# A change to a kernel

A Trainium2 kernel in Tile. Each change is traced through the code before it is run; then its result is given, and at the end why.

## The inputs

The reference program's inputs, by name, type and shape:

~~~text
x: float32 [4, 1024, 512]
ctx_768: float32 [4, 1024, 384]
L0_xattn_Wq: float32 [512, 1024]
L0_xattn_Wk: float32 [384, 1024]
L0_xattn_Wv: float32 [384, 1024]
L0_xattn_Wo: float32 [1024, 512]
L0_xattn_bo: float32 [512]
L0_xattn_gamma: float32 [512]
L0_xattn_beta: float32 [512]
L1_xattn_norm_w: float32 [512]
L1_xattn_wq: float32 [512, 512]
L1_xattn_wkv: float32 [384, 1024]
L1_xattn_wout: float32 [512, 512]
~~~

## The kernel

This version passes the check below. Lines that stand in the diff are not repeated here, as marked.

~~~python
from collections import deque
from contextlib import ExitStack
import numpy as np
import concourse.bass as bass
import concourse.tile as tile
from concourse import mybir
from concourse._compat import with_exitstack
from concourse.masks import make_identity
F32 = mybir.dt.float32
AF = mybir.ActivationFunctionType
ALU = mybir.AluOpType
AX = mybir.AxisListType
P = 128
S = 1024
NT = S // P
DQ = 512
NQ = DQ // P
DC = 384
NC_ = DC // P
H = 16
HD0 = 64
INNER = H * HD0
NPAIR = INNER // P
HD1 = 32
NGRP = DQ // P
FH = DQ // 2
EPS = 1e-5
EPS_L2 = 1e-12
class Units:
# ... lines 30 to 35 stand in the diff
        return sum(c for c, _ in self.todo)
# ... lines 37 to 51 stand in the diff
    x, c = a["x"], a["ctx_768"]
# ... lines 53 to 66 stand in the diff
        if turn[0]:
            nc.scalar.copy(dst, src)
        else:
# ... lines 70 to 75 stand in the diff
    for i, n in enumerate(("gamma", "beta", "norm_w")):
        nc.scalar.dma_start(cols[:, i, :], a[n])
    bo = const.tile([P, DQ], F32, name="bo")
    nc.scalar.dma_start(bo, a["bo"].partition_broadcast(P))
    cos = const.tile([P, NT, HD1], F32, name="cos")
    nc.scalar.dma_start(cos, a["cos"])
    sin = const.tile([P, NT, HD1], F32, name="sin")
    nc.scalar.dma_start(sin, a["sin"])
    def rsqrt(o, v):
        nc.gpsimd.tensor_tensor(o, v, nhalf[:, : v.shape[1]], ALU.pow)
    def context_units(b, ct):
        raws = {}
        def load(h):
            for t in range(4 * h, 4 * h + 4):
                raws[t] = sb.tile([P, DC], F32, tag="row", bufs=5, name=f"c_{b}_{t}")
                nc.sync.dma_start(raws[t], c[b, t * P : (t + 1) * P, :])
        def turn_over(h, k):
            if k == 0:
                ct.append(sb.tile([P, NC_, 512], F32, tag="ctxT", bufs=2, name=f"cT_{b}_{h}"))
            pp = bank(f"ptc_{b}_{h}_{k}")
            for t in range(4):
                nc.tensor.transpose(pp[:, t * P : (t + 1) * P], raws[4 * h + t][:, k * P : (k + 1) * P], ident)
            evac(ct[h][:, k, :], pp)
        res = []
        for h in range(2):
            res.append((0.0, lambda h=h: load(h)))
            res += [(0.45, lambda h=h, k=k: turn_over(h, k)) for k in range(NC_)]
        return res
    def norm_units(b, layer, hT, rows):
        got = {}
        def stats(h):
            src = rows(h)
            rs = sb.tile([P, 4], F32, tag="rs", bufs=2, name=f"rs{layer}_{b}_{h}")
            xn = []
            if layer == 0:
                mv = sb.tile([P, 4, 2], F32, tag="mv", bufs=2, name=f"mv_{b}_{h}")
                for t in range(4):
                    st = sb.tile([P, 6], F32, tag="st", bufs=2, name=f"st_{b}_{h}_{t}")
                    nc.vector.bn_stats(st, src[t])
                    nc.vector.bn_aggr(mv[:, t, :], st)
                ve = sb.tile([P, 4], F32, tag="ve", bufs=2, name=f"ve_{b}_{h}")
                nc.gpsimd.tensor_scalar(ve, mv[:, :, 1], 1.0, EPS, ALU.mult, ALU.add)
                rsqrt(rs, ve)
                for t in range(4):
                    nc.vector.tensor_scalar(
                        src[t], src[t], mv[:, t, 0:1], rs[:, t : t + 1], ALU.subtract, ALU.mult
                    )
                xn = src
            else:
                ss = sb.tile([P, 4], F32, tag="ve", bufs=2, name=f"ss_{b}_{h}")
                for t in range(4):
                    xn.append(sb.tile([P, DQ], F32, tag="row", bufs=5, name=f"xn_{b}_{h}_{t}"))
                    nc.scalar.activation(xn[t], src[t], AF.Square, accum_out=ss[:, t : t + 1])
                ms = sb.tile([P, 4], F32, tag="ms", bufs=2, name=f"ms_{b}_{h}")
                nc.gpsimd.tensor_scalar(ms, ss, 1.0 / DQ, EPS, ALU.mult, ALU.add)
                rsqrt(rs, ms)
                for t in range(4):
                    nc.vector.tensor_scalar_mul(xn[t], src[t], rs[:, t : t + 1])
            got[h] = xn
        def turn_over(h, k):
            if k == 0:
                hT.append(sb.tile([P, NQ, 512], F32, tag="hT", bufs=2, name=f"hT{layer}_{b}_{h}"))
            pp = bank(f"pth{layer}_{b}_{h}_{k}")
            for t in range(4):
                nc.tensor.transpose(pp[:, t * P : (t + 1) * P], got[h][t][:, k * P : (k + 1) * P], ident)
            if layer == 0:
                nc.scalar.activation(
                    hT[h][:, k, :], pp, AF.Identity, bias=cols[:, 1, k : k + 1], scale=cols[:, 0, k : k + 1]
                )
            else:
                nc.vector.tensor_scalar_mul(hT[h][:, k, :], pp, cols[:, 2, k : k + 1])
        return [
            [(0.0, lambda h=h: stats(h))] + [(0.45, lambda h=h, k=k: turn_over(h, k)) for k in range(NQ)]
            for h in range(2)
        ]
    def load_rows(b):
        def rows(h):
            res = []
            for t in range(4 * h, 4 * h + 4):
                r = sb.tile([P, DQ], F32, tag="row", bufs=5, name=f"xr_{b}_{t}")
                nc.sync.dma_start(r, x[b, t * P : (t + 1) * P, :])
                res.append(r)
            return res
        return rows
    def load_x(b, xt):
        for t in range(NT):
            xt.append(sb.tile([P, DQ], F32, tag="x", bufs=8, name=f"x_{b}_{t}"))
            nc.sync.dma_start(xt[t], x[b, t * P : (t + 1) * P, :])
            nc.gpsimd.tensor_add(xt[t], xt[t], bo)
    def add_units(xt, lhs, w, name, cs, then=None):
        n = len(cs)
        def one(t, i, pp=[None]):
            if i == 0:
                pp[0] = bank(f"{name}_{t}")
            nc.tensor.matmul(
                pp[0], lhs(cs[i])[:, t * P : (t + 1) * P], w(cs[i]), start=i == 0, stop=i == n - 1
            )
            if i == n - 1:
                nc.vector.tensor_add(xt[t], xt[t], pp[0])
                if then is not None:
                    then(t)
        return [[(0.86, lambda t=t, i=i: one(t, i)) for i in range(n)] for t in range(NT)]
    def pair_load(b, p):
        w = sb.tile([P, NQ + 2 * NC_, P], F32, tag="wpair", bufs=2, name=f"w_{b}_{p}")
        f = slice(p * P, (p + 1) * P)
        nc.sync.dma_start(w[:, :NQ, :], a["Wq"][:, f].rearrange("(n p) m -> p n m", p=P))
        nc.sync.dma_start(w[:, NQ : NQ + NC_, :], a["Wk"][:, f].rearrange("(n p) m -> p n m", p=P))
        nc.sync.dma_start(w[:, NQ + NC_ :, :], a["Wv"][:, f].rearrange("(n p) m -> p n m", p=P))
        return w
    def pair_units(b, p, w, hT, ct, res):
# ... lines 186 to 207 stand in the diff
            if t == 3:
                evac(res["v"][:, 4 * h : 4 * h + 4, :].rearrange("p t f -> p (t f)"), st["pp"])
        return (
            [(0.86, lambda h=h, k=k: project("kT", ct, NQ, NC_, h, k)) for h in range(2) for k in range(NC_)]
            + [(0.86, lambda h=h, k=k: project("qT", hT, 0, NQ, h, k)) for h in range(2) for k in range(NQ)]
            + [(0.66, lambda h=h, t=t: values(h, t)) for h in range(2) for t in range(4)]
        )
    BQ = 2
    r = [slice(j * HD0, (j + 1) * HD0) for j in range(2)]
    class Attention0:
        def __init__(self, b, units):
            self.b, self.u = b, units
            self.turned = None
            self.blocks = deque()
# ... lines 222 to 228 stand in the diff
                        sc[j][:, kb * 512 : (kb + 1) * 512],
                        pr["qT"][r[j], i * P : (i + 1) * P],
                        pr["kT"][r[j], kb * 512 : (kb + 1) * 512],
                        start=True,
                        stop=True,
                    )
            return sc
        def step(self, p, i, pr, us):
            n = f"{self.b}_{p}_{i}"
            sc = self.scores(p, i, pr)
            m = sb.tile([P, 2], F32, tag="m", bufs=3, name=f"m_{n}")
            l = sb.tile([P, 2], F32, tag="l", bufs=3, name=f"l_{n}")
            li = sb.tile([P, 2], F32, tag="li", bufs=3, name=f"li_{n}")
            e = [sb.tile([P, S], F32, tag="e", bufs=4, name=f"e0_{n}_{j}") for j in range(2)]
            def top(j):
                nc.vector.tensor_reduce(m[:, j : j + 1], sc[j], AX.X, ALU.max, negate=True)
# ... lines 245 to 266 stand in the diff
                HD0**-0.5,
                0.0,
                ALU.mult,
# ... lines 270 to 300 stand in the diff
                if i % BQ == BQ - 1:
                    self.blocks.append((p, i // BQ, pr))
                self.turned = None
        def product(self):
            p, q, pr = self.blocks.popleft()
# ... lines 306 to 333 stand in the diff
        f0, f1 = half * FH, (half + 1) * FH
        wk = sb.tile([P, NC_, 2, FH], F32, tag="wkv", bufs=1, name=f"wkv_{half}")
        for i in range(2):
            nc.sync.dma_start(
                wk[:, :, i, :], a["wkv"][:, i * DQ + f0 : i * DQ + f1].rearrange("(n p) m -> p n m", p=P)
            )
# ... lines 340 to 346 stand in the diff
            return ap.rearrange("p (t h d) -> p t h d", t=TH, d=HD1)
        def spread(ap):
            return ap.unsqueeze(2).to_broadcast([P, TH, FH // HD1, ap.shape[2]])
        def project(t0, i):
            if i == 0:
                tiles[t0] = [bank(f"{name}_p{t0}")]
            pp = tiles[t0][0]
            t = t0 + i
            for k in range(nk):
                nc.tensor.matmul(
                    pp[:, i * FH : (i + 1) * FH],
                    src[t // 4][:, k, (t % 4) * P : (t % 4 + 1) * P],
                    w(k),
                    start=k == 0,
                    stop=k == nk - 1,
# ... lines 362 to 425 stand in the diff
                    st["pp"][:, i * FH : (i + 1) * FH],
                    ct[t // 4][:, k, (t % 4) * P : (t % 4 + 1) * P],
                    wk[:, k, 1, :],
                    start=k == 0,
# ... lines 430 to 507 stand in the diff
        return w
    def flat(lists):
# ... lines 510 to 544 stand in the diff
            elif p % 2 == 0:
                if p == 2:
                    load_x(b, xt)
                i = p // 2 - 1
                wo[i] = wo_load(a["Wo"], i, f"wo0_{b}_{i}")
                outs = add_units(
                    xt,
                    lambda n: pairs[n]["vals"],
                    lambda n, i=i: wo[i][:, n % 2, :],
                    f"po0_{b}_{i}",
                    (p - 2, p - 1),
                )
# ... lines 557 to 621 stand in the diff
    work.add(tail)
    work.drain()
def _rope_tables():
    inv_freq = 1.0 / 10000.0 ** (np.arange(0, HD1, 2, dtype=np.float32) / HD1)
    freqs = np.einsum("i,j->ij", np.arange(S, dtype=np.float32), inv_freq)
    emb = np.concatenate([freqs, freqs], axis=-1)
    cos, sin = np.cos(emb).astype(np.float32), np.sin(emb).astype(np.float32)
    sin[:, : HD1 // 2] *= -1
    return [np.ascontiguousarray(v.reshape(NT, P, HD1).transpose(1, 0, 2)) for v in (cos, sin)]
def kernel(**inputs):
    import concourse.bacc as bacc
    from concourse.bass_utils import run_bass_kernel_spmd as run
    def by_feature(v):
        return np.ascontiguousarray(np.asarray(v).reshape(NQ, P).T)
    L0, L1 = "L0_xattn_", "L1_xattn_"
    given = {n: np.ascontiguousarray(inputs[n]) for n in ("x", "ctx_768")}
    given |= {n: np.ascontiguousarray(inputs[L0 + n]) for n in ("Wq", "Wk", "Wv", "Wo", "bo")}
    given |= {n: by_feature(inputs[L0 + n]) for n in ("gamma", "beta")}
    given |= {n: np.ascontiguousarray(inputs[L1 + n]) for n in ("wq", "wkv", "wout")}
    given["norm_w"] = by_feature(inputs[L1 + "norm_w"])
    given["cos"], given["sin"] = _rope_tables()
    nc = bacc.Bacc("TRN2", target_bir_lowering=False, num_devices=1)
    arrays = {f"in_{n}_dram": v for n, v in given.items()}
    aps = {n: nc.dram_tensor(f"in_{n}_dram", v.shape, F32, kind="ExternalInput").ap() for n, v in given.items()}
    out = nc.dram_tensor("out_0_dram", given["x"].shape, F32, kind="ExternalOutput").ap()
    with tile.TileContext(nc) as tc:
        xattn_kernel(tc, aps, out)
    r = run(nc, [arrays], core_ids=[0])
    return r.results[0]["out_0_dram"]
~~~

## The check

Each version is built for the chip and then run in the instruction-level simulator with its race detector on. The run must end, and the outputs must be finite and agree with the reference within bounds. A version can fail by a data race, a semaphore race, a deadlock, NaN or inf, wrong values, a read of memory that it has not written, or a refusal by the build. The simulator fills memory that was never written with NaN and refuses most reads of bytes that still belong to an earlier tile. Tile gives a tile its slot at its first write; tiles of one tag take their slots in the order in which the code first writes them, while other ready work may be reordered; a deadlock over slots is found when the kernel is built.

## Change 1, to the kernel above

~~~diff
--- before.py
+++ after.py
@@ -30,6 +30,7 @@
     def __init__(self):
         self.todo = deque()
         self.owed = 0.0
+        self.done = 0
     def add(self, units):
         self.todo.extend(units)
     def total(self):
@@ -37,15 +38,32 @@
     def fill(self, us):
         self.owed += us
         while self.todo and self.owed > 0:
-            c, f = self.todo.popleft()
-            f()
-            self.owed -= c
+            self.owed -= self.one()
         if not self.todo:
             self.owed = min(self.owed, 0.0)
+    def one(self):
+        c, f = self.todo.popleft()
+        f()
+        self.done += 1
+        return c
+    def end(self):
+        return self.done + len(self.todo)
+    def until(self, end):
+        while self.done < end:
+            self.owed -= self.one()
     def drain(self):
-        while self.todo:
-            self.todo.popleft()[1]()
+        self.until(self.end())
         self.owed = 0.0
+def weave(chains, lag):
+    res = []
+    for i in range(len(chains) + lag):
+        if i < len(chains):
+            res += chains[i][0]
+        if 0 < i <= len(chains):
+            res += chains[i - 1][1]
+        if i >= lag:
+            res += chains[i - lag][2]
+    return res
 @with_exitstack
 def xattn_kernel(ctx: ExitStack, tc: tile.TileContext, a: dict, out: bass.AP):
     nc = tc.nc
@@ -53,14 +71,15 @@
     B = x.shape[0]
     const = ctx.enter_context(tc.tile_pool(name="const", bufs=1))
     sb = ctx.enter_context(tc.tile_pool(name="sb", bufs=2))
-    ps_s = ctx.enter_context(tc.tile_pool(name="ps_s", bufs=2, space=bass.MemoryType.PSUM))
-    ps_t = ctx.enter_context(tc.tile_pool(name="ps_t", bufs=2, space=bass.MemoryType.PSUM))
-    ps_f = ctx.enter_context(tc.tile_pool(name="ps_f", bufs=2, space=bass.MemoryType.PSUM))
+    ps_s = ctx.enter_context(tc.tile_pool(name="ps_s", bufs=3, space=bass.MemoryType.PSUM))
+    ps_f = ctx.enter_context(tc.tile_pool(name="ps_f", bufs=1, space=bass.MemoryType.PSUM))
     ctx.enter_context(tc.manual_schedule())
+    def score(name, shape=(P, S)):
+        return ps_s.tile(list(shape), F32, tag="s", name=name)
+    which = {"n": 0, "one": False}
     def bank(name):
-        return ps_f.tile([P, 512], F32, tag="f", name=name)
-    def tbank(name):
-        return ps_t.tile([P, 512], F32, tag="t", name=name)
+        which["n"] = 1 if which["one"] else which["n"] ^ 1
+        return ps_f.tile([P, 512], F32, tag=f"f{which['n']}", name=name)
     turn = [0]
     def evac(dst, src):
         turn[0] ^= 1
@@ -70,6 +89,8 @@
             nc.vector.tensor_copy(dst, src)
     ident = const.tile([P, P], F32, name="ident")
     make_identity(nc, ident)
+    ones = const.tile([P, HD1], F32, name="ones")
+    nc.gpsimd.memset(ones, 1.0)
     nhalf = const.tile([P, 16], F32, name="nhalf")
     nc.gpsimd.memset(nhalf, -0.5)
     cols = const.tile([P, 3, NQ], F32, name="cols")
@@ -186,22 +207,22 @@
         n = f"{b}_{p}"
         def project(what, src, w0, nk, h, k, st={}):
             if h == 0 and k == 0:
-                res[what] = sb.tile([P, S], F32, tag="qk", bufs=6, name=f"{what}0_{n}")
+                res[what] = sb.tile([P, S], F32, tag="qk", bufs=8, name=f"{what}0_{n}")
             if k == 0:
                 st["pp"] = bank(f"p{what}0_{n}_{h}")
-            nc.tensor.matmul(st["pp"], w[:, w0 + k, :], src[h][:, k, :], start=k == 0, stop=k == nk - 1)
+            nc.tensor.matmul(st["pp"], w()[:, w0 + k, :], src[h][:, k, :], start=k == 0, stop=k == nk - 1)
             if k == nk - 1:
                 evac(res[what][:, h * 512 : (h + 1) * 512], st["pp"])
         def values(h, t, st={}):
             if h == 0 and t == 0:
-                res["v"] = sb.tile([P, NT, P], F32, tag="v", bufs=2, name=f"v0_{n}")
+                res["v"] = sb.tile([P, NT, P], F32, tag="v", bufs=3, name=f"v0_{n}")
             if t == 0:
                 st["pp"] = bank(f"pv0_{n}_{h}")
             for k in range(NC_):
                 nc.tensor.matmul(
                     st["pp"][:, t * P : (t + 1) * P],
                     ct[h][:, k, t * P : (t + 1) * P],
-                    w[:, NQ + NC_ + k, :],
+                    w()[:, NQ + NC_ + k, :],
                     start=k == 0,
                     stop=k == NC_ - 1,
                 )
@@ -222,7 +243,7 @@
             self.e, self.rb, self.eT = {}, {}, {}
         def scores(self, p, i, pr):
             n = f"{self.b}_{p}_{i}"
-            sc = [ps_s.tile([P, S], F32, tag="s", name=f"s0_{n}_{j}") for j in range(2)]
+            sc = [score(f"s0_{n}_{j}") for j in range(2)]
             for kb in range(2):
                 for j in range(2):
                     nc.tensor.matmul(
@@ -245,22 +266,21 @@
             def exp(j):
                 nc.scalar.activation(e[j], sc[j], AF.Exp, bias=m[:, j : j + 1], accum_out=l[:, j : j + 1])
             top(0)
-            self.turn_over(0, 0)
-            self.turn_over(0, 1)
+            self.turn_over(0)
             exp(0)
             top(1)
-            self.u.fill(us * 0.4)
-            self.turn_over(1, 0)
+            self.turned_evac(0)
+            self.u.fill(us * 0.5)
             exp(1)
-            self.u.fill(us * 0.4)
-            self.turn_over(1, 1)
+            self.turn_over(1)
+            self.turned_evac(1)
             whole = bool(self.blocks)
             self.turned_over()
-            self.u.fill(us * 0.2)
+            self.u.fill(us * 0.5)
             if whole:
                 self.product()
             nc.vector.reciprocal(li, l)
-            rb = sb.tile([P, P], F32, tag="rb", bufs=4, name=f"rb_{n}")
+            rb = sb.tile([P, P], F32, tag="rb", bufs=3, name=f"rb_{n}")
             nc.gpsimd.tensor_scalar(
                 rb.rearrange("p (j d) -> p j d", j=2),
                 li.unsqueeze(2).to_broadcast([P, 2, HD0]),
@@ -270,31 +290,29 @@
                 ALU.add,
             )
             self.turned = (p, i, pr, e, rb)
-        def turn_over(self, j, g):
+        def turn_over(self, j):
             if self.turned is None:
                 return
             p, i, pr, e, rb = self.turned
             key = (p, i // BQ)
-            if (j, g) == (0, 0) and i % BQ == 0:
+            if j == 0 and i % BQ == 0:
                 self.eT[key] = [
                     sb.tile([P, NT, BQ * P], F32, tag="big", bufs=4, name=f"eT_{self.b}_{p}_{i}_{jj}")
                     for jj in range(2)
                 ]
                 self.rb[key] = []
-            if (j, g) == (0, 0):
+            if j == 0:
                 self.rb[key].append(rb)
-            pp = tbank(f"pe_{self.b}_{p}_{i}_{j}_{g}")
-            for k in range(4):
-                nc.tensor.transpose(
-                    pp[:, k * P : (k + 1) * P], e[j][:, (4 * g + k) * P : (4 * g + k + 1) * P], ident
-                )
-            i0 = i % BQ
-            to = self.eT[key][j][:, 4 * g : 4 * g + 4, i0 * P : (i0 + 1) * P]
-            of = pp.rearrange("p (k q) -> p k q", q=P)
-            if g == 0:
-                nc.scalar.copy(to, of)
-            else:
-                nc.vector.tensor_copy(to, of)
+            pp = score(f"pe_{self.b}_{p}_{i}_{j}", (P, NT, P))
+            for k in range(NT):
+                nc.tensor.transpose(pp[:, k, :], e[j][:, k * P : (k + 1) * P], ident)
+            to = self.eT[key][j][:, :, i % BQ * P : (i % BQ + 1) * P]
+            self.pp = (to, pp)
+            nc.scalar.copy(to[:, :4], pp[:, :4])
+        def turned_evac(self, j):
+            if self.turned is not None:
+                to, pp = self.pp
+                nc.vector.tensor_copy(to[:, 4:], pp[:, 4:])
         def turned_over(self):
             if self.turned is not None:
                 p, i, pr, _, _ = self.turned
@@ -306,28 +324,27 @@
             n = f"{self.b}_{p}_{q}"
             eT = self.eT.pop((p, q))
             W = BQ * P
-            rT = tbank(f"rT_{n}")
+            av = bank(f"av_{n}")
             for k, rb in enumerate(self.rb.pop((p, q))):
-                nc.tensor.transpose(rT[:, k * P : (k + 1) * P], rb, ident)
-            rs = sb.tile([P, W], F32, tag="rTs", bufs=2, name=f"rTs_{n}")
-            nc.scalar.copy(rs, rT[:, :W])
-            av = bank(f"av_{n}")
+                nc.tensor.transpose(av[:, W + k * P : W + (k + 1) * P], rb, ident)
             for k in range(NT):
                 for j in range(2):
                     nc.tensor.matmul(
                         av[r[j], :W], pr["v"][:, k, r[j]], eT[j][:, k, :], start=k == 0, stop=k == NT - 1
                     )
             if q == 0:
-                pr["vals"] = sb.tile([P, S], F32, tag="vals", bufs=6, name=f"vals0_{self.b}_{p}")
-            nc.vector.tensor_mul(pr["vals"][:, q * W : (q + 1) * W], av[:, :W], rs)
-        def finish(self):
+                pr["vals"] = sb.tile([P, S], F32, tag="vals", bufs=5, name=f"vals0_{self.b}_{p}")
+            o = pr["vals"][:, q * W : (q + 1) * W]
+            nc.scalar.copy(o, av[:, W:])
+            nc.vector.tensor_mul(o, av[:, :W], o)
+        def finish(self, us):
             for j in range(2):
-                for g in range(2):
-                    self.turn_over(j, g)
-                    self.u.fill(0.9)
+                self.turn_over(j)
+                self.turned_evac(j)
+                self.u.fill(us * 0.25)
             self.turned_over()
             while self.blocks:
-                self.u.fill(1.8)
+                self.u.fill(us * 0.25)
                 self.product()
     TH = 2
     def half_load(half):
@@ -340,7 +357,7 @@
         wq = sb.tile([P, NQ, FH], F32, tag="wpair", bufs=2, name=f"wq1_{half}")
         nc.sync.dma_start(wq, a["wq"][:, f0:f1].rearrange("(n p) m -> p n m", p=P))
         return wk, wq
-    def rotated_units(dst, src, nk, w, name):
+    def rotated_chains(dst, src, nk, w, name):
         hd, nh = HD1 // 2, TH * FH // HD1
         tiles = {}
         def heads(ap):
@@ -362,64 +379,51 @@
                 )
             if i < TH - 1:
                 return
+            sq = sb.tile([P, TH * FH], F32, tag="sq", bufs=1, name=f"{name}_q{t0}")
+            nc.scalar.activation(sq, pp, AF.Square)
             c_, s_ = cos[:, t0 : t0 + TH, :], sin[:, t0 : t0 + TH, :]
-            t1 = sb.tile([P, TH * FH], F32, tag="t1", bufs=2, name=f"{name}_a{t0}")
-            t2 = sb.tile([P, TH * FH], F32, tag="t2", bufs=2, name=f"{name}_b{t0}")
+            t1 = sb.tile([P, TH * FH], F32, tag="t1", bufs=3, name=f"{name}_a{t0}")
+            t2 = sb.tile([P, TH * FH], F32, tag="t2", bufs=1, name=f"{name}_b{t0}")
             nc.vector.tensor_mul(heads(t1), heads(pp), spread(c_))
             nc.vector.tensor_mul(heads(t2)[:, :, :, :hd], heads(pp)[:, :, :, hd:], spread(s_[:, :, :hd]))
             nc.vector.tensor_mul(heads(t2)[:, :, :, hd:], heads(pp)[:, :, :, :hd], spread(s_[:, :, hd:]))
             nc.gpsimd.tensor_add(t1, t1, t2)
-            nc.gpsimd.tensor_mul(t2, t1, t1)
-            tiles[t0] = [t1, t2]
-        def lengths(t0):
-            t1, t2 = tiles[t0]
             ss = sb.tile([P, nh], F32, tag="ss", bufs=2, name=f"{name}_s{t0}")
-            nc.vector.tensor_reduce(ss, t2.rearrange("p (h d) -> p h d", d=HD1), AX.X, ALU.add)
+            nc.vector.tensor_reduce(ss, sq.rearrange("p (h d) -> p h d", d=HD1), AX.X, ALU.add)
             sm = sb.tile([P, nh], F32, tag="sm", bufs=2, name=f"{name}_m{t0}")
             nc.gpsimd.tensor_scalar_max(sm, ss, EPS_L2 * EPS_L2)
             ri = sb.tile([P, nh], F32, tag="ri", bufs=2, name=f"{name}_r{t0}")
             rsqrt(ri, sm)
-            nc.gpsimd.tensor_mul(
-                t2.rearrange("p (h d) -> p h d", d=HD1),
-                t1.rearrange("p (h d) -> p h d", d=HD1),
-                ri.unsqueeze(2).to_broadcast([P, nh, HD1]),
-            )
+            t1h = t1.rearrange("p (h d) -> p h d", d=HD1)
+            nc.gpsimd.tensor_mul(t1h, t1h, ri.unsqueeze(2).to_broadcast([P, nh, HD1]))
+            tiles[t0] = t1
         def turn_over(t0):
-            if t0 == 0:
-                dst.extend(sb.tile([P, S], F32, tag="qk", bufs=6, name=f"{name}_{g}") for g in range(2))
-            t2 = tiles.pop(t0)[1]
+            t1 = tiles.pop(t0)
             pt = bank(f"{name}_t{t0}")
             for g in range(2):
                 for i in range(TH):
                     nc.tensor.transpose(
                         pt[:, (g * TH + i) * P : (g * TH + i + 1) * P],
-                        t2[:, i * FH + g * P : i * FH + (g + 1) * P],
+                        t1[:, i * FH + g * P : i * FH + (g + 1) * P],
                         ident,
                     )
             nc.scalar.copy(dst[0][:, t0 * P : (t0 + TH) * P], pt[:, : TH * P])
             nc.vector.tensor_copy(dst[1][:, t0 * P : (t0 + TH) * P], pt[:, TH * P :])
         cost = 0.44 * nk
-        res = []
-        for t0 in range(0, NT + TH, TH):
-            if t0 < NT:
-                res.append((cost, lambda t0=t0: project(t0, 0)))
-            if t0 > 0:
-                res.append((0.0, lambda t0=t0: lengths(t0 - TH)))
-            if t0 < NT:
-                res.append((cost, lambda t0=t0: project(t0, 1)))
-            if t0 > 0:
-                res.append((0.45, lambda t0=t0: turn_over(t0 - TH)))
-        return res
-    def value_units(b, half, wk, ct, v):
+        return [
+            (
+                [(cost, lambda t0=t0, i=i: project(t0, i)) for i in range(TH)],
+                [],
+                [(0.45, lambda t0=t0: turn_over(t0))],
+            )
+            for t0 in range(0, NT, TH)
+        ]
+    def qk_tiles(name):
+        return [sb.tile([P, S], F32, tag="qk", bufs=8, name=f"{name}_{g}") for g in range(2)]
+    def value_chains(v, wk, ct, name):
         def one(t0, i, st={}):
-            if t0 == 0 and i == 0:
-                for g in range(2):
-                    v.append(
-                        sb.tile([P, NT, 4, 2, HD1], F32, tag="big", bufs=4, name=f"v1_{b}_{half}_{g}")
-                    )
-                    nc.gpsimd.memset(v[g][:, :, :, 1, :], 1.0)
             if i == 0:
-                st["pp"] = bank(f"pv1_{b}_{half}_{t0}")
+                st["pp"] = bank(f"{name}_{t0}")
             t = t0 + i
             for k in range(NC_):
                 nc.tensor.matmul(
@@ -430,78 +434,72 @@
                     stop=k == NC_ - 1,
                 )
             if i == TH - 1:
-                pv = st["pp"].rearrange("p (t g h d) -> p g t h d", t=TH, g=2, d=HD1)
-                nc.scalar.copy(v[0][:, t0 : t0 + TH, :, 0, :], pv[:, 0])
-                nc.vector.tensor_copy(v[1][:, t0 : t0 + TH, :, 0, :], pv[:, 1])
-        return [(1.3, lambda t0=t0, i=i: one(t0, i)) for t0 in range(0, NT, TH) for i in range(TH)]
+                pv = st["pp"].rearrange("p (t g d) -> p g t d", t=TH, g=2)
+                nc.scalar.copy(v[0][:, t0 : t0 + TH, :], pv[:, 0])
+                nc.vector.tensor_copy(v[1][:, t0 : t0 + TH, :], pv[:, 1])
+        return [([(1.3, lambda t0=t0, i=i: one(t0, i)) for i in range(TH)], [], []) for t0 in range(0, NT, TH)]
+    WQ = 256
     class Attention1:
         def __init__(self, b, units):
             self.b, self.u = b, units
             self.last = None
             self.av = None
-        def step(self, half, g, qb, k, kT, qT, v, res, us):
-            n = f"{self.b}_{half}_{g}_{qb}_{k}"
-            sc = [ps_s.tile([P, 2, 512], F32, tag="s", name=f"s1_{n}_{u}") for u in range(2)]
-            for j in range(4):
-                rr = slice(j * HD1, (j + 1) * HD1)
-                nc.tensor.matmul(
-                    sc[j // 2][:, j % 2, :],
-                    kT[g][rr, k * P : (k + 1) * P],
-                    qT[g][rr, qb * 512 : (qb + 1) * 512],
-                    start=True,
-                    stop=True,
-                )
+            self.n = 0
+            self.both = sb.tile([P, 2, 4, WQ], F32, tag="big", bufs=4, name=f"both_{b}")
+            self.avs = sb.tile([P, 2, 2, WQ], F32, tag="big", bufs=4, name=f"avs_{b}")
+        def step(self, half, g, qb, kk, kT, qT, v, o, us):
+            n = f"{self.b}_{half}_{g}_{qb}_{kk}"
+            sc = [score(f"s1_{n}_{u}", (P, 2, 2, WQ)) for u in range(2)]
+            for c in range(2):
+                for j in range(4):
+                    rr = slice(j * HD1, (j + 1) * HD1)
+                    k = 2 * kk + c
+                    nc.tensor.matmul(
+                        sc[j // 2][:, j % 2, c, :],
+                        kT[g][rr, k * P : (k + 1) * P],
+                        qT[g][rr, qb * WQ : (qb + 1) * WQ],
+                        start=True,
+                        stop=True,
+                    )
             es = []
             for u in range(2):
-                e = sb.tile([P, 2, 512], F32, tag="e", bufs=4, name=f"e1_{n}_{u}")
+                e = sb.tile([P, 2, 2, WQ], F32, tag="e", bufs=4, name=f"e1_{n}_{u}")
                 nc.scalar.activation(e, sc[u], AF.Exp, scale=float(np.sqrt(np.float32(HD1))))
                 es.append(e)
+            self.n ^= 1
+            both = self.both[:, self.n]
+            for u in range(2):
+                nc.vector.tensor_add(both[:, 2 * u : 2 * u + 2, :], es[u][:, :, 0, :], es[u][:, :, 1, :])
             self.product()
             self.u.fill(us)
-            self.last = (half, g, qb, k, v, es, res)
+            self.last = (half, g, qb, kk, v, es, both, o)
         def product(self):
             if self.last is None:
                 return
-            half, g, qb, k, v, es, res = self.last
+            half, g, qb, kk, v, es, both, o = self.last
             n = f"{self.b}_{half}_{g}_{qb}"
-            if k == 0:
-                self.av = [tbank(f"av1_{n}_{u}") for u in range(2)]
+            if kk == 0:
+                self.av = ps_f.tile([P, 2, WQ], F32, tag="f0", name=f"av1_{n}")
+            first, end = kk == 0, kk == NT // 2 - 1
+            for c in range(2):
+                for j in range(4):
+                    rr = slice(j * HD1, (j + 1) * HD1)
+                    nc.tensor.matmul(
+                        self.av[rr, 0, :],
+                        v[g][:, 2 * kk + c, rr],
+                        es[j // 2][:, j % 2, c, :],
+                        start=first and c == 0,
+                        stop=end and c == 1,
+                    )
             for j in range(4):
-                u, rr = j // 2, slice(j % 2 * 2 * HD1, (j % 2 + 1) * 2 * HD1)
-                nc.tensor.matmul(
-                    self.av[u][rr, :],
-                    v[g][:, k, j].rearrange("p c d -> p (c d)"),
-                    es[u][:, j % 2, :],
-                    start=k == 0,
-                    stop=k == NT - 1,
-                )
-            if k == NT - 1:
-                self.divide(half, g, qb, res)
+                rr = slice(j * HD1, (j + 1) * HD1)
+                nc.tensor.matmul(self.av[rr, 1, :], ones, both[:, j, :], start=first, stop=end)
+            if end:
+                s = self.avs[:, qb % 2]
+                nc.scalar.copy(s, self.av)
+                nc.vector.reciprocal(s[:, 1, :], s[:, 1, :])
+                nc.vector.tensor_mul(o[g][:, qb * WQ : (qb + 1) * WQ], s[:, 0, :], s[:, 1, :])
             self.last = None
-        def divide(self, half, g, qb, res):
-            n = f"{self.b}_{half}_{g}_{qb}"
-            if qb == 0:
-                res.append(sb.tile([P, S], F32, tag="vals", bufs=6, name=f"o1_{self.b}_{half}_{g}"))
-            o = res[-1]
-            got = []
-            for u in range(2):
-                s = sb.tile([P, 512], F32, tag="avs", bufs=2, name=f"avs_{n}_{u}")
-                if u == 0:
-                    nc.vector.tensor_copy(s, self.av[u])
-                else:
-                    nc.scalar.copy(s, self.av[u])
-                got.append(s)
-            rc = [sb.tile([P, 512], F32, tag="rc", bufs=2, name=f"rc_{n}_{u}") for u in range(2)]
-            for j in range(4):
-                u, r0 = j // 2, j % 2 * 2 * HD1
-                nc.vector.reciprocal(rc[u][r0 : r0 + HD1], got[u][r0 + HD1 : r0 + 2 * HD1])
-            for j in range(4):
-                u, r0 = j // 2, j % 2 * 2 * HD1
-                nc.gpsimd.tensor_mul(
-                    o[j * HD1 : (j + 1) * HD1, qb * 512 : (qb + 1) * 512],
-                    got[u][r0 : r0 + HD1],
-                    rc[u][r0 : r0 + HD1],
-                )
     def wo_load(src, i, name):
         w = sb.tile([P, 2, DQ], F32, tag="wo", bufs=2, name=name)
         nc.sync.dma_start(w, src[i * 2 * P : (i + 1) * 2 * P, :].rearrange("(n p) m -> p n m", p=P))
@@ -510,35 +508,42 @@
         return [u for lst in lists for u in lst]
     def prepare_units(b):
         st = {"ct": [], "hT": [], "pairs": [{} for _ in range(NPAIR)]}
+        w = {}
         def load():
-            st["w"] = pair_load(b, 0)
-        def first():
-            return pair_units(b, 0, st["w"], st["hT"], st["ct"], st["pairs"][0])
+            w[0] = pair_load(b, 0)
+        def project(p):
+            def begin():
+                if p + 1 < NPAIR:
+                    w[p + 1] = pair_load(b, p + 1)
+            return [(0.0, begin)] + pair_units(b, p, lambda: w[p], st["hT"], st["ct"], st["pairs"][p])
+        st["project"] = project
         norms = norm_units(b, 0, st["hT"], load_rows(b))
-        units = [(0.0, load)] + context_units(b, st["ct"]) + flat(norms)
-        return st, units, first
+        return st, [(0.0, load)] + context_units(b, st["ct"]) + flat(norms)
     work = Units()
-    st, units, first = prepare_units(0)
+    st, units = prepare_units(0)
     work.add(units)
-    work.drain()
-    work.add(first())
+    work.add(st["project"](0))
     work.drain()
     tail = []
     for b in range(B):
         ct, hT, pairs = st["ct"], st["hT"], st["pairs"]
         xt = []
         att = Attention0(b, work)
-        w = {}
         wo = {}
+        last = []
         for p in range(NPAIR):
-            if p + 1 < NPAIR:
-                w[p + 1] = pair_load(b, p + 1)
-                proj = pair_units(b, p + 1, w[p + 1], hT, ct, pairs[p + 1])
+            if b == 0 and p == 0:
+                work.add(st["project"](1))
+            if p + 2 < NPAIR:
+                work.add(st["project"](p + 2))
+            elif p == 6:
+                wk, wq = half_load(0)
+                kT = qk_tiles(f"k1_{b}_0")
+                qT = qk_tiles(f"q1_{b}_0")
+                work.add(weave(rotated_chains(kT, ct, NC_, lambda k, wk=wk: wk[:, k, 0, :], f"k1_{b}_0"), 2))
             else:
-                proj = []
-                wk, wq = half_load(0)
-                kT = []
-                proj = rotated_units(kT, ct, NC_, lambda k, wk=wk: wk[:, k, 0, :], f"k1_{b}_0")
+                v = [sb.tile([P, NT, P], F32, tag="v", bufs=3, name=f"v1_{b}_0_{g}") for g in range(2)]
+                work.add(weave(value_chains(v, wk, ct, f"pv1_{b}_0"), 1))
             other = []
             if p < 2:
                 other = tail[p * len(tail) // 2 : (p + 1) * len(tail) // 2]
@@ -557,65 +562,83 @@
                 other = flat(outs[:4])
             else:
                 other = flat(outs[4:])
-            work.add(proj)
             left = sum(c for c, _ in other)
+            if p == NPAIR - 1:
+                wo[3] = wo_load(a["Wo"], 3, f"wo0_{b}_3")
+                outs = add_units(
+                    xt, lambda n: pairs[n]["vals"], lambda n: wo[3][:, n % 2, :], f"po0_{b}_3", (6, 7)
+                )
+                xnT = []
+                norms = norm_units(b, 1, xnT, lambda h: xt[4 * h : 4 * h + 4])
+                last = flat(outs[:4]) + norms[0][:1]
+                left += sum(c for c, _ in last)
             for i in range(NT):
                 if i == 2:
                     work.add(other)
-                    left = 0.0
+                    left -= sum(c for c, _ in other)
+                if i == 6:
+                    work.add(last)
+                    left -= sum(c for c, _ in last)
                 att.step(p, i, pairs[p], (work.total() + left) / (NT - i))
-            work.drain()
-        wo[3] = wo_load(a["Wo"], 3, f"wo0_{b}_3")
-        wo1 = [wo_load(a["wout"], i, f"wo1_{b}_{i}") for i in range(2)]
-        outs = add_units(
-            xt, lambda n: pairs[n]["vals"], lambda n: wo[3][:, n % 2, :], f"po0_{b}_3", (6, 7)
-        )
-        att.finish()
-        xnT = []
-        norms = norm_units(b, 1, xnT, lambda h: xt[4 * h : 4 * h + 4])
-        v, qT = [], []
-        values = value_units(b, 0, wk, ct, v)
-        work.add(flat(outs[:4]))
-        work.add(norms[0][:1])
-        work.add(flat(outs[4:]))
-        work.add(norms[0][1:] + norms[1][:1])
-        work.add(values[:4])
-        work.add(norms[1][1:])
-        work.add(rotated_units(qT, xnT, NQ, lambda k: wq[:, k, :], f"q1_{b}_0"))
-        work.add(values[4:])
+            if p < NPAIR - 1:
+                work.drain()
+        wk1, wq1 = half_load(1)
+        qT_ch = rotated_chains(qT, xnT, NQ, lambda k: wq[:, k, :], f"q1_{b}_0")
+        kT1 = qk_tiles(f"k1_{b}_1")
+        qT1 = qk_tiles(f"q1_{b}_1")
+        k1_ch = rotated_chains(kT1, ct, NC_, lambda k: wk1[:, k, 0, :], f"k1_{b}_1")
+        q1_ch = rotated_chains(qT1, xnT, NQ, lambda k: wq1[:, k, :], f"q1_{b}_1")
+        chains = [(k1_ch[0][0] + norms[0][1:], [], k1_ch[0][2]), qT_ch[0], qT_ch[1], k1_ch[1]]
+        work.add(weave(chains, 2))
+        att.finish(work.total() * 0.7)
         work.drain()
+        which["one"] = True
         att1 = Attention1(b, work)
-        o = []
-        first = None
+        o = [
+            sb.tile([P, S], F32, tag="vals", bufs=5, name=f"o1_{b}_{g}") if g < 2 else None
+            for g in range(4)
+        ]
         for half in range(2):
+            n = 0
             if half == 0:
-                wk1, wq1 = half_load(1)
-                kT1, qT1, v1 = [], [], []
-                work.add(rotated_units(kT1, ct, NC_, lambda k: wk1[:, k, 0, :], f"k1_{b}_1"))
-                work.add(value_units(b, 1, wk1, ct, v1))
-                work.add(rotated_units(qT1, xnT, NQ, lambda k: wq1[:, k, :], f"q1_{b}_1"))
-            elif b + 1 < B:
-                st, units, first = prepare_units(b + 1)
-                work.add(units)
-            n = 0
-            for g in range(2):
-                for qb in range(2):
-                    for k in range(NT):
-                        if n == 8 and first is not None:
-                            work.drain()
-                            work.add(first())
-                        att1.step(half, g, qb, k, kT, qT, v, o, work.total() / (32 - n))
+                v1 = sb.tile([P, 2, NT, P], F32, tag="big", bufs=4, name=f"v1_{b}_1")
+                v1 = [v1[:, g] for g in range(2)]
+                work.add(flat(outs[4:]) + norms[1][:1])
+                chains = [(k1_ch[2][0] + norms[1][1:], [], k1_ch[2][2]), qT_ch[2], qT_ch[3], k1_ch[3]]
+                work.add(weave(chains, 2))
+                early = work.end()
+                vs = value_chains(v1, wk1, ct, f"pv1_{b}_1")
+                work.add(weave([c for cs in zip(q1_ch, vs) for c in cs], 2))
+            else:
+                for g in range(2, 4):
+                    o[g] = sb.tile([P, S], F32, tag="vals", bufs=5, name=f"o1_{b}_{g}")
+                wo1 = [wo_load(a["wout"], i, f"wo1_{b}_{i}") for i in range(2)]
+                if b + 1 < B:
+                    st, units = prepare_units(b + 1)
+                    work.add(units)
+                work.add(
+                    flat(add_units(xt, lambda n: o[n], lambda n: wo1[0][:, n % 2, :], f"po1_{b}_0", (0, 1)))
+                )
+                if b + 1 < B:
+                    work.add(st["project"](0) + st["project"](1))
+            for qb in range(S // WQ):
+                for g in range(2):
+                    for kk in range(NT // 2):
+                        if half == 0 and n == 16:
+                            work.until(early)
+                        att1.step(half, g, qb, kk, kT, qT, v, o[2 * half :], work.total() / (32 - n))
                         n += 1
             work.drain()
             kT, qT, v = kT1, qT1, v1
         att1.product()
+        which["one"] = False
         tail = flat(
             add_units(
                 xt,
                 lambda n, o=o: o[n],
-                lambda n, wo1=wo1: wo1[n // 2][:, n % 2, :],
-                f"po1_{b}",
-                (0, 1, 2, 3),
+                lambda n, wo1=wo1: wo1[1][:, n % 2, :],
+                f"po1_{b}_1",
+                (2, 3),
                 then=lambda t, b=b, xt=xt: nc.sync.dma_start(out[b, t * P : (t + 1) * P, :], xt[t]),
             )
         )
~~~

### Trace

1. Hunks in order.
 - `Units` gains `done`, `one`, `end` and `until`. `weave` orders chains of units.
 - PSUM: `ps_s` goes to `bufs=3` and serves scores and turned tiles. `ps_t` goes away. `ps_f` becomes `bufs=1` with tags `f0` and `f1`, chosen by `which`.
 - A `ones` tile [128, 32] is added, filled by a GpSimd memset.
 - `pair_units`: `qk` has 8 slots, `v` has 3, and `w` becomes a callable.
 - `Attention0`: transposes take one two-bank tile. `product` puts rT and av in one bank. `vals` has 5 slots.
 - `rotated_chains`: squares come from `pp`, with tags `sq`, `t1` (3) and `t2` (1).
 - `value_chains`: writes tiles [P, NT, P], tag `v` for half 0 and `big` for half 1.
 - `Attention1`: query blocks of 256, `both`, `avs`, and denominators from `ones`.
 - Driver: projections run two pairs ahead, values of half 0 run in p = 7, and no drain stands between p = 7 and `att.finish`.

2. PSUM space. A score tile is 1024 fp32 = 4 KiB, two banks, so three slots take 6 banks. `f0` and `f1` take one each. The total is 8 of 8, which fits.

3. `Units`. `fill` subtracts the cost that `one` returns. `drain` runs `until(done + len(todo))`. `end` is taken once and `one` raises `done`, so this ends; no unit shown adds to `todo`.

4. Names. `w()` gives `w[p]`. `w[0]` is loaded by the first unit and `w[p+1]` by `begin` of project(p), so each load is written before its matmuls. `ones` is written once, before its reads. Its shape [128, 32] as the stationary operand yields 32 output partitions, matching `rr`.

5. `Attention0.product`. `av[:, W + k*P ...]` receives complete transposes, then `av[r[j], :W]` starts with `start=k == 0`. Does the start harm the right half? It clears bits and not data, and nothing accumulates onto the right half afterwards. The groups j = 0 and j = 1 occupy quadrants 0-1 and 2-3. `tensor_mul(o, av[:, :W], o)` has a single PSUM input. The block is sound.

6. Can an open unit's bank meet a product's bank? A unit holds X and a product takes Y. A clash needs a second product while X is open. Products are two steps apart. With about 17.3 us of units per pair, two steps fill about 4.3 us, while the longest group (4 x 0.86) is 3.44 us. The group closes first.

7. `t1` with lag 2: chains i, i-1 and i-2 are live together, which is three tiles for three slots. `t2` and `sq` are consumed within the same unit. These counts hold.

8. `qk`: during attention on pair p, pairs p, p+1 and p+2 make 6 of 8. Entering half 0, kT, qT, kT1 and qT1 make 8, and pair 7 has finished its scores. This holds.

9. `v`, pairs 0 to 7. When do readers of `v_p` end? Step i calls `turned_over` for step i-1, and `whole` is read before that call. So block (p, 3) is appended in step 0 of pair p+1 and its `product` runs at the end of step 1. For project(p+2) the values come after 14 projection units (12 us), well past step 1, so slot p-1 is free. The early pairs close.

10. `v` at p = 7. Before step 0, `work.drain()` has emptied the queue (p = 6 < NPAIR - 1) and set `owed` to 0. The `else` branch creates two tiles `v1_{b}_0_{g}` under tag `v` and adds `value_chains` as the first work in the queue. Live then are v_7, and v_6, because product(6, 3) is still to come in step 1. v_5 is free, since product(5, 3) ran in step 1 of p = 6. Of three slots exactly one is free.

11. How soon are both new tiles written? Queue total is 8 x 1.3 = 10.4. `left` is `outs[4:]`, 8 x 0.86 = 6.88, plus `outs[:4]`, 6.88. So us = 24.16 / 8 = 3.02, and the first `fill(us * 0.5)` adds 1.51. Unit (0, 0) leaves 0.21 > 0, so unit (0, 1) also runs. Its end writes `nc.scalar.copy(v[0][...])` and `nc.vector.tensor_copy(v[1][...])`. `v[0]` takes the free slot. `v[1]` needs the slot of v_6.

12. Can v_6 be released? Its last readers are the matmuls of product(6, 3), `pr["v"][:, k, r[j]]`, written later in step 1. In code order the Vector copy to `v[1]` waits for them. Behind it on Vector stand `turned_evac(0)`'s neighbours and step 1's `top(0)`. Product(6, 3) needs eT halves that `turned_evac(1)` of step 0 writes on Vector, after the blocked copy. That is a cycle.

13. Does reordering other ready work escape it? Follow the banks. Chain 0 took tag X and cannot release it until its copy to `v[1]` is done. Fill two of step 0 leaves 0.42 and runs one unit: chain 1 takes Y. Step 1's first fill leaves 0.63 and runs chain 1's end, whose Vector copy also goes to `v[1]`, so Y stays held. The second fill leaves 0.84 and runs one unit: chain 2 asks for X. Then product(6, 3) calls `bank`, which toggles to Y. With `bufs=1`, Y waits for `v[1]`, `v[1]` waits for v_6, and v_6 waits for product(6, 3). The cycle stands even if Vector work overtakes.

14. `Attention1` PSUM bits. `self.av` is [P, 2, 256] fp32 = 2048 bytes, one bank. At kk = 0, `av[rr, 0, :]` starts at c = 0 and adds at c = 1. Then `av[rr, 1, :]` starts with `start=first` on the same quadrant. The Trainium skill's PSUM page states that a starting matmul clears the written bits of the whole bank in its quadrants. At kk = 1, c = 0, `start` is False with clear bits, so the product of keys 0-255 is overwritten. At kk = 2 and 3 it adds. The numerator lacks 256 of 1024 keys while the denominator keeps them all. Values would be wrong on a chip, if the kernel ever ran there.

15. Remaining places. o[0..3] plus the next batch's first `vals` are five of five, and o[0], o[1] are released by `po1_{b}_0`. `big` holds `both`, `avs` and `v1` after the eT tiles are finished. The SBUF total is not formed here.

16. Weighing. Two faults are found. The lost partial sum of step 14 appears only in a run. The slot cycle of steps 10 to 13 binds on every order and is met when the kernel is built. The forecast is a deadlock over the `v` slots at p = 7, step 0.

Verdict before the run: it deadlocks (chance of passing: 3 in 100).

### Result

The version deadlocked.

~~~text
DeadlockException: Deadlock detected!
Tile wkv_1_4274 (needed by I-4275, InstDMACopy from kernel.py::354) is waiting for a slot of tag 'wkv' of pool 'sb' (bufs=1); all of that tag's slots are held by wkv_0_3233.
Tile v1_0_0_1_3790 (needed by I-3826, InstTensorCopy from kernel.py::439) is waiting for a slot of tag 'v' of pool 'sb' (bufs=3); all of that tag's slots are held by v0_0_6_2525, v0_0_7_3007, v1_0_0_0_3789.
Tile pe_0_7_0_0_3860 (needed by I-3861, InstMatmult from kernel.py::308) is waiting for a slot of tag 's' of pool 'ps_s' (bufs=3); all of that tag's slots are held by pe_0_6_7_1_3828, s0_0_7_1_0_3846, s0_0_7_1_1_3847.
If the tiles on a line above must be live at the same time, raise bufs= for their tag or give some of them another tag.
  line 670, in kernel: with tile.TileContext(nc) as tc:
~~~

## Trying a fix

Steps 10 to 13 found it: `v1_0_0_1_3790` waits on `v`, whose three slots hold `v0_0_6_2525`, `v0_0_7_3007` and `v1_0_0_0_3789`. The `wkv_1_4274` and `pe_0_7_0_0_3860` lines follow from that wait. The second `start` of step 14, on `av[rr, 1, :]`, is mended too.

~~~diff
--- before.py
+++ after.py
@@ -494,5 +494,5 @@
             for j in range(4):
                 rr = slice(j * HD1, (j + 1) * HD1)
-                nc.tensor.matmul(self.av[rr, 1, :], ones, both[:, j, :], start=first, stop=end)
+                nc.tensor.matmul(self.av[rr, 1, :], ones, both[:, j, :], start=False, stop=end)
             if end:
                 s = self.avs[:, qb % 2]
@@ -544,5 +544,4 @@
             else:
                 v = [sb.tile([P, NT, P], F32, tag="v", bufs=3, name=f"v1_{b}_0_{g}") for g in range(2)]
-                work.add(weave(value_chains(v, wk, ct, f"pv1_{b}_0"), 1))
             other = []
             if p < 2:
@@ -563,4 +562,7 @@
             else:
                 other = flat(outs[4:])
+            if p == NPAIR - 1:
+                work.add(other)
+                other = weave(value_chains(v, wk, ct, f"pv1_{b}_0"), 1)
             left = sum(c for c, _ in other)
             if p == NPAIR - 1:
~~~

At p = 7 the output units of pairs 4 and 5 now go first, and the values enter at i == 2, after `product(6, 3)`; two slots are then free beside v_7. No tile is added. The numerator's start clears each quadrant's bank, so the first `ones` matmul overwrites and later ones add. The risks are another slot wait behind this one, and the check's treatment of `start=False` on fresh columns. Chance of passing: 80 in 100.

The patched version stopped with an error in the simulator.

~~~text
RuntimeError: I-4634: start=False matmul into av1_0_0_0_0_4529 outside an open accumulation group in that PSUM bank (none started, already stopped, or the data belongs to another group): missing start=True?
~~~

### A second try, on top of the first

The slot deadlock is gone; the mend of step 14 fell short. The message names I-4634, a `start=False` matmul into `av1_0_0_0_0_4529`. In `product`, eight numerators follow the tile's number, so the first `ones` matmul is likely I-4538. A step makes 28 numbered items: 2 score tiles, 8 score matmuls, 2 `e` tiles, 2 exps, 2 adds and 12 product matmuls. With about 4 for the filling unit, three steps on is 4538 + 96 = 4634, the first `ones` matmul at kk = 3. Just before it, the numerator with `stop=end and c == 1` closed the quadrant's group. The first try joined both column halves under one start and left two stops. With the one start kept, the repair stops once, at the last matmul of each quadrant, which is the `ones` matmul with `stop=end`.

~~~diff
--- before.py
+++ after.py
@@ -490,5 +490,5 @@
                         es[j // 2][:, j % 2, c, :],
                         start=first and c == 0,
-                        stop=end and c == 1,
+                        stop=False,
                     )
             for j in range(4):
~~~

Each quadrant now has one start, on the numerator at kk = 0 and c = 0, and one stop, on the `ones` matmul at kk = 3. Earlier `start=False` matmuls into the second half passed, so the check does not demand a start per column range. The numerators of j = 1 to 3 passed after the stop of j = 0, so the group is kept per quadrant. The risk is a complaint at the read of the numerator columns, or a later fault. Chance of passing: 80 in 100.

The patched version passed the check.

The run confirms that both faults are gone for the check; the patched version was not run on a chip. The patch cures the slot cycle. It gives up the values' overlap with steps 0 and 1, where output units now run. The count to I-4634 in try 2 assumed about 4 items of filling per step, and the message gives no kk. `stop=False` changes no chip result, since `last_mm` has no effect there. So the second try alone only satisfies the check, and the cures are in the first: the later queueing of the values and `start=False` on the `ones` matmuls.

## Why change 1 failed

The rule is the check's: a tile takes its slot at its first write, and a cycle over slots is a deadlock at build. Before the change `value_units` was queued after `att.finish()` and wrote tiles of tag `big`, so no write of half 0's values could precede the last reader of a `v` tile.

The second rule is on the Trainium skill's PSUM page: a start clears the written bits of the whole bank in its quadrants, and a matmul without start overwrites where the bit is clear. The check adds, as its message puts it, that a `start=False` matmul like the ones here must fall in an open group. Before the change the ones stood beside the values in `v`, so one matmul with one start wrote numerator and denominator together.

The repair queues the value chains at i = 2, after product (6, 3), and gives both column halves one start and one stop.

On a chip. The build stops while the instructions are being ordered, so no program exists and nothing reaches a chip.

The trace in hindsight. Steps 10 to 12 decided it: one free slot, two new tiles, and the last reader of v_6 placed after the Vector copy.

Step 13 has two false numbers. "Step 1's first fill leaves 0.63": `us` is recomputed as (6.5 + 13.76) / 7 = 2.89, so the balance is -0.88 + 1.45 = 0.57. "The second fill leaves 0.84": the value is 0.71. The same units run. Its bank cycle is unconfirmed: no line of the message names `f0` or `f1`.

Step 14's second fault was not run as it stood. By the skill page on PSUM it stands: keys 0 to 255 drop from the numerator. The patched version lacks it, with no start on the `ones` matmuls.

Step 15 left the SBUF total unformed. The patched version adds no tile and was built, so the tiles fit.

To carry over. When work that first-writes new tiles of a shared tag is moved earlier in a queue, count the slots at that write. If the write must wait for a held slot, check that no last reader of that slot depends in turn on the write, be it through data, through another tile's slot or through the order of an engine's instructions.
